# A change to a kernel

A Trainium2 kernel in Tile. Each change is traced through the code before it is run; then its result is given, and at the end why.

## The inputs

From the reference program:

~~~python
kernel_name = 'mk_perceiver_d2_seqx_r4_81c5ff'
~~~

The reference program's inputs, by name, type and shape:

~~~text
x: float32 [16, 64, 256]
ctx_1024: float32 [16, 1601, 256]
mask_BxS2_if0: int32 [16, 1601]
L0_xattn_Wk: float32 [256, 256]
L0_xattn_bk: float32 [256]
L0_xattn_Wv: float32 [256, 256]
L0_xattn_bv: float32 [256]
L0_xattn_Wq: float32 [256, 256]
L0_xattn_bq: float32 [256]
L0_xattn_Woff: float32 [80, 256]
L0_xattn_boff: float32 [80]
L0_xattn_Wo: float32 [256, 256]
L0_xattn_bo: float32 [256]
L0_attn_Wq: float32 [256, 256]
L0_attn_bq: float32 [256]
L0_attn_Wk: float32 [256, 256]
L0_attn_bk: float32 [256]
L0_attn_Wv: float32 [256, 256]
L0_attn_bv: float32 [256]
L0_attn_Wo: float32 [256, 256]
L0_attn_bo: float32 [256]
L0_attn_layerscale: float32 [256]
L0_ffn_router_scale: float32 [256]
L0_ffn_router_w: float32 [256, 8]
L0_ffn_gating_w: float32 [8, 2, 512, 256]
L0_ffn_linear_w: float32 [8, 512, 256]
L0_ffn_per_expert_scale: float32 [8]
L1_xattn_Wq: float32 [256, 1024]
L1_xattn_Wk: float32 [256, 1024]
L1_xattn_Wv: float32 [256, 1024]
L1_xattn_Wk_ip: float32 [256, 1024]
L1_xattn_Wv_ip: float32 [256, 1024]
L1_xattn_Wo: float32 [1024, 256]
L1_xattn_bo: float32 [256]
L1_attn_in_proj_w: float32 [512, 256]
L1_attn_conv_w: float32 [256, 4]
L1_attn_conv_b: float32 [256]
L1_attn_x_proj_w: float32 [33, 256]
L1_attn_A_log: float32 [256, 16]
L1_attn_D_param: float32 [256]
L1_attn_out_proj_w: float32 [256, 256]
L1_ffn_router_w: float32 [32, 256]
L1_ffn_router_bias: float32 [32]
L1_ffn_gate_w: float32 [32, 128, 256]
L1_ffn_up_w: float32 [32, 128, 256]
L1_ffn_down_w: float32 [32, 256, 128]
L1_ffn_sgate_w: float32 [512, 256]
L1_ffn_sup_w: float32 [512, 256]
L1_ffn_sdown_w: float32 [256, 512]
~~~

## The kernel

This version passes the check below. Parts that the changes do not touch are left out, as marked.

~~~python
import math
from contextlib import ExitStack
import concourse.bass as bass
import concourse.tile as tile
from concourse import mybir
from concourse._compat import with_exitstack
from concourse.masks import make_identity
F32 = mybir.dt.float32
I32 = mybir.dt.int32
AF = mybir.ActivationFunctionType
ALU = mybir.AluOpType
AX = mybir.AxisListType
PSUM = bass.MemoryType.PSUM
DRAM = bass.MemoryType.DRAM
P = 128
B, S, D = 16, 64, 256
M = 1601
KC = D // P
# ... lines 19 to 21 left out
HU = 4
APART, AFTER = 16.0, 42.0
RP = 4
E0, HID0, TOP0 = 8, 512, 2
H1, HD1, INNER, TEXT = 16, 64, 1024, 77
IMG = M - TEXT
NHP = H1 // 2
CM = IMG // P
CR = IMG - CM * P
NCH = CM + 1
NB = NCH // 4
NST, NCONV = 16, 4
E1, HID1, TOP1, HS1 = 32, 128, 4, 512
NPAIR = B * S // P
# ... lines 36 to 41 stand in the diff
BIAS_A = [("bkv", 512), ("bq", 256), ("boff", NS), ("bo", 256), ("abqkv", 768), ("abo", 256),
          ("als", 256), ("pes", E0), ("xbo", 256)]
@with_exitstack
def perceiver_kernel(ctx: ExitStack, tc: tile.TileContext, a: dict, out: bass.AP):
    nc = tc.nc
    def mk(pool, shape, tag, dtype=F32, bufs=None):
        return pool.tile(list(shape), dtype, tag=tag, name=tag, bufs=bufs)
    const = ctx.enter_context(tc.tile_pool(name="const", bufs=1))
    small = ctx.enter_context(tc.tile_pool(name="small", bufs=3))
    dram = ctx.enter_context(tc.tile_pool(name="dram", bufs=1, space=DRAM))
    ident = mk(const, [P, P], "ident")
    make_identity(nc, ident)
    x4 = mk(const, [P, NPAIR, D], "x4")
# ... lines 55 to 59 left out
    def mm(o, pairs):
        for i, (l, r) in enumerate(pairs):
            nc.tensor.matmul(o, lhsT=l, rhs=r, start=i == 0, stop=i == len(pairs) - 1)
    def layer_norm(pairs, tag):
        n = len(pairs)
        mv = mk(small, [P, n, 2], f"mv{n}")
        for i, (x, _) in enumerate(pairs):
# ... lines 67 to 74 left out
        for i, (x, o) in enumerate(pairs):
# ... lines 76 to 107 left out
    def bank():
        return mk(pmm, [P, 512], "mm")
# ... lines 110 to 117 left out
    def load(pool, tag, src, shape, bufs=None):
# ... lines 119 to 121 left out
    def normed(tiles, tag, pool):
        xn = mk(pool, [P, len(tiles), D], tag + "n", bufs=1)
        layer_norm([(x4[:, j, :], xn[:, i, :]) for i, j in enumerate(tiles)], tag)
        return xn
    def turned(xn, n, tag, pool):
        xt = mk(pool, [P, KC, n * P], tag + "t", bufs=1)
        for i in range(0, n, 2):
            m = min(2, n - i)
            tp = transposes([xn[:, i + t, k * P : (k + 1) * P] for k in range(KC) for t in range(m)])
            nc.scalar.copy(
                xt[:, :, i * P : (i + m) * P].rearrange("p k (t n) -> p k t n", n=P),
                tp[:, : KC * m, :].rearrange("p (k t) n -> p k t n", t=m),
            )
        return xt
    def biases(pool, tag, names, src):
        at, i0, o = 0, None, {}
# ... lines 138 to 147 left out
        for _ in range(n):
            next(z, None)
    def drain(z):
        for _ in z:
            pass
    def chain(gens):
        for z in gens:
            yield from z() if callable(z) else z
# ... lines 156 to 164 left out
    xw = sx.enter_context(tc.tile_pool(name="xw", bufs=1))
# ... lines 166 to 170 left out
    cvs = {}
    sgp = ExitStack()
    tc.swap_default_side()
    gp = sgp.enter_context(tc.tile_pool(name="gp", bufs=2))
# ... lines 175 to 193 left out
    nc.scalar.dma_start(out=x4, in_=a["x"].rearrange("(t p) d -> p t d", p=P))
# ... lines 195 to 197 left out
    wq = load(sp, "wq", a["wqT"].rearrange(kp, p=P), [P, KC, D], 1)
    woff = load(sp, "woff", a["woffT"].rearrange(kp, p=P), [P, KC, NS], 1)
    bqc = load(sp, "bqc", a["bq"].rearrange("(k p) -> p k", p=P), [P, KC], 1)
    qp = mk(gp, [P, NPAIR, D], "qp", bufs=1)
    wt = mk(gp, [P, NPAIR, NS, 2], "wt", bufs=1)
    ix = mk(gp, [P, NPAIR, NS], "ix", I32, bufs=1)
    qb = mk(gp, [P, NPAIR, H0], "qb", bufs=1)
# ... lines 205 to 208 left out
    for j in range(2):
        r = slice(j * S, (j + 1) * S)
        nc.gpsimd.iota(qi[r].rearrange("p (h k) -> p h k", h=H0), [[0, H0], [1, NK]], base=LEFT, channel_multiplier=1)
        nc.gpsimd.iota(hi[r].rearrange("p (h k) -> p h k", h=H0), [[M, H0], [0, NK]], base=j * M * H0, channel_multiplier=0)
    lt, sgn, la, nla, il, zl = (mk1(NPAIR, n) for n in ("lt", "sgn", "la", "nla", "il", "zl"))
    qref, hbase = mk1(NS, "qref"), mk1(NS, "hbase")
    def lengths():
# ... lines 216 to 225 left out
        pl = bank()
        dge = dg.rearrange("p (j two) -> p two j", two=2)
        for j in range(2):
            nc.tensor.matmul(pl[j * S : (j + 1) * S, :NPAIR], lhsT=ones, rhs=dge[:, j, :], start=True, stop=True)
        nc.vector.tensor_copy(lt, pl[:, :NPAIR])
# ... lines 231 to 234 left out
        nc.vector.reciprocal(il, la)
        nc.vector.tensor_scalar(zl, il, 0.0, None, ALU.mult)
        yield
# ... lines 238 to 244 stand in the diff
            pq = bank()
            mm(pq[:, :D], [(xt[:, k, t * P : (t + 1) * P], wq[:, k, :]) for k in range(KC)])
            nc.vector.tensor_tensor(qp[:, t0 + t, :], pq[:, :D], bias["bq"], ALU.add)
        qt = mk(sp, [P, KC, TOK], "qt", bufs=1)
        for e in range(KC):
            pq = bank()
            mm(pq[:, :TOK], [(wq[:, k, e * P : (e + 1) * P], xt[:, k, :]) for k in range(KC)])
            nc.vector.tensor_scalar(qt[:, e, :], pq[:, :TOK], bqc[:, e : e + 1], None, ALU.add)
# ... lines 253 to 256 left out
        for t in range(TG):
            j = t0 + t
            c = slice(j, j + 1)
            po = bank()
            mm(po[:, :NS], [(qt[:, e, t * P : (t + 1) * P], woff[:, e, :]) for e in range(KC)])
            xs, us = x_[:, t, :], u[:, t, :]
            nc.vector.tensor_tensor(xs, po[:, :NS], bias["boff"], ALU.add)
# ... lines 264 to 281 left out
        wg_ = wt[:, t0 : t0 + TG]
# ... lines 283 to 288 left out
        for t in range(TG):
            j = t0 + t
            nc.vector.tensor_scalar(wt[:, j], wt[:, j], zl[:, j : j + 1], None, ALU.add)
            nc.vector.tensor_tensor(f0[:, t, :], f0[:, t, :], hbase, ALU.add)
        nc.vector.tensor_scalar(ix[:, t0 : t0 + TG, :], f0, float(2 * HD0), None, ALU.mult)
        for t in range(TG):
            y = mk(gp, [P, D], "pr", bufs=1)
            nc.vector.tensor_tensor(
                y.rearrange("p (h d) -> p h d", d=HD0), qp[:, t0 + t, :].rearrange("p (h d) -> p h d", d=HD0),
                bias["bkv"].rearrange("p (h e) -> p h e", h=H0)[:, :, :HD0], ALU.mult,
            )
            nc.vector.tensor_reduce(qb[:, t0 + t, :], y.rearrange("p (h d) -> p h d", d=HD0), AX.X, ALU.add)
        yield
    def keys_values():
        held = kv = None
# ... lines 304 to 319 left out
        for i, (b, m0, r) in enumerate(spans):
            w = min(P, M - m0)
            cx = cxs.pop(i)
# ... lines 323 to 341 left out
    units = [(j, h0) for j in range(NPAIR) for h0 in range(0, H0, HU)]
    gts = {}
    def gather(k):
        i, half = divmod(k, 2)
        j, h0 = units[i]
        if half == 0:
# ... lines 348 to 350 left out
        c0 = h0 * NK + half * n
        ig = mk(gp, [P, n], "ig", I32, bufs=4)
        nc.vector.tensor_copy(ig, ix[:, j, c0 : c0 + n])
        for s in range(n):
            nc.gpsimd.indirect_dma_start(
                out=gf[:, (half * n + s) * 4 * HD0 : (half * n + s + 1) * 4 * HD0],
                out_offset=None,
                in_=tables[j],
                in_offset=bass.IndirectOffsetOnAxis(ap=ig[:, s : s + 1], axis=1),
            )
# ... lines 361 to 367 stand in the diff
        gt = gts.pop(i)
        w = wt[:, j, h0 * NK : h0 * NK + n, :].rearrange("p (h k) c -> p h (k c)", k=NK)
# ... lines 370 to 373 left out
        s2 = mk(gp, [P, HU, 2 * NK], "s2")
        nc.vector.tensor_reduce(s2, pr, AX.X, ALU.add)
        nc.vector.tensor_tensor(s2, s2, qb[:, j, hs].unsqueeze(2).to_broadcast([P, HU, 2 * NK]), ALU.add)
        nc.vector.tensor_tensor(s2, s2, w, ALU.mult)
        sc = mk(gp, [P, HU, NK], "sc")
        nc.vector.tensor_reduce(sc, s2.rearrange("p h (k c) -> p h k c", c=2), AX.X, ALU.add)
# ... lines 380 to 388 left out
        nc.vector.tensor_tensor(
            s2.rearrange("p h (k c) -> p h k c", c=2),
# ... lines 391 to 394 left out
        nc.vector.tensor_tensor(pr, gt[:, :, :, HD0:], s2.unsqueeze(3).to_broadcast(sh), ALU.mult)
        c4 = cv[:, h0 * HD0 : (h0 + HU) * HD0].rearrange("p (h d) -> p h d", d=HD0)
        nc.vector.tensor_reduce(c4, pr.rearrange("p h j d -> p h d j"), AX.X, ALU.add)
        nc.vector.tensor_reduce(mx, s2, AX.X, ALU.add)
# ... lines 399 to 405 left out
    def texts(tp_):
        rows = B * TEXT
        nt = (rows + P - 1) // P
        txs = [mk(tp_, [P, 4, D], "vtw", bufs=3) for _ in range(0, nt, 4)]
        for b in range(B):
            r = b * TEXT
            while r < (b + 1) * TEXT:
# ... lines 413 to 428 left out
        for c in range(nt):
# ... lines 430 to 435 left out
        for q in range(B // 4):
            for hp in range(NHP):
                if hp % 4 == 0:
                    kt = mk(tp_, [P, 4, n4], "kts", bufs=2)
                pk = bank()
                mm(pk[:, :n4], [(wkt[:, k, hp * P : (hp + 1) * P], tt[:, k, q * n4 : (q + 1) * n4]) for k in range(KC)])
                nc.scalar.copy(kt[:, hp % 4, :], pk[:, :n4])
                if hp % 4 == 3:
                    for i in range(4):
                        nc.sync.dma_start(out=ktd[q * 4 + i, :, hp - 3 : hp + 1, :], in_=kt[:, :, i * TEXT : (i + 1) * TEXT])
                if hp % 2:
                    yield
        for c in range(nt):
            w = min(P, rows - c * P)
            v = mk(tp_, [P, INNER], "vtw", bufs=3)
            for h in range(2):
                pv = bank()
                mm(pv[:w], [(tt[:, k, c * P : c * P + w], wvt[:, k, h * 512 : (h + 1) * 512]) for k in range(KC)])
                nc.scalar.copy(v[:w, h * 512 : (h + 1) * 512], pv[:w])
            nc.sync.dma_start(out=vtd[c * P : c * P + w, :], in_=v[:w])
# ... lines 456 to 462 stand in the diff
        def __init__(self, pool, nt, ne, top):
            self.pool, self.nt, self.ne, self.top = pool, nt, ne, top
            self.nb = blocks_of(nt, ne, top)
            self.rank, self.mask, self.gate = (mk(pool, [P, nt, ne], t, bufs=1) for t in ("rank", "mask", "gate"))
# ... lines 467 to 470 left out
            self.col, self.tok = mk(pool, [P, P], "col", I32, bufs=1), mk(pool, [P, nt], "tok", I32, bufs=1)
            nc.gpsimd.iota(self.col, [[1, P]], base=0, channel_multiplier=0)
            nc.gpsimd.iota(self.tok, [[P, nt]], base=0, channel_multiplier=1)
        def number(self, j):
            ne = self.ne
            nc.vector.tensor_tensor_scan(self.rank[:, j, :], self.on[:, :ne], self.mask[:, j, :], 0.0, ALU.mult, ALU.add)
            nc.vector.tensor_tensor(self.rank[:, j, :], self.rank[:, j, :], self.mask[:, j, :], ALU.mult)
        def floor(self, y):
# ... lines 479 to 481 left out
            nc.vector.tensor_copy(yf, yi)
            nc.vector.tensor_tensor(y, yf, y, ALU.is_gt)
# ... lines 484 to 493 stand in the diff
            nc.vector.tensor_copy(pos.rearrange("p t e -> p (t e)"), pc)
            run_ = mk(rp, [P, nt + 1, ne], "run", bufs=1)
            nc.vector.tensor_scalar(run_[:, 0, :], on[:, :ne], 0.0, None, ALU.mult)
            for t in range(nt):
                nc.vector.tensor_tensor(run_[:, t + 1, :], pt_[:, t * ne : (t + 1) * ne], run_[:, t, :], ALU.add)
            nc.vector.tensor_tensor(pos, pos, run_[:, :nt, :], ALU.add)
            yield
            own, end, base = (mk(rp, [P, ne], t, bufs=1) for t in ("nb", "end", "base"))
            nc.vector.tensor_scalar(own, run_[:, nt, :], float(P - 1), 1.0 / P, ALU.add, ALU.mult)
            self.floor(own)
            nc.vector.tensor_tensor_scan(end, on[:, :ne], own, 0.0, ALU.mult, ALU.add)
            nc.vector.tensor_tensor(base, end, own, ALU.subtract)
            nc.vector.scalar_tensor_tensor(pos, base.unsqueeze(1).to_broadcast(sh), float(P), pos, ALU.mult, ALU.add)
            sl, bk, self.w = (mk(rp, [P, top, nt], t, bufs=1) for t in ("slf", "bk", "gk"))
            tmp = mk(rp, sh, "tmp", bufs=1)
            for k in range(top):
# ... lines 510 to 512 left out
            tk, cf = mk(rp, [P, nt], "tokf", bufs=1), mk(rp, [P, P], "colf", bufs=1)
            nc.vector.tensor_copy(tk, self.tok)
            nc.vector.tensor_copy(cf, self.col)
            nc.vector.tensor_scalar(end, end, tk[:, :1], None, ALU.is_le)
            ev = mk(rp, [P, 1], "ev", bufs=1)
            nc.vector.tensor_reduce(ev, end, AX.X, ALU.add)
            nc.vector.tensor_scalar(ev, ev, float(ne - 1), None, ALU.min)
            yield
            pe = bank()
            nc.tensor.matmul(pe[:1, :nb], lhsT=ev[:nb], rhs=ident[:nb, :nb], start=True, stop=True)
            self.slot = mk(rp, [P, top, nt], "sli", I32, bufs=1)
            nc.vector.tensor_copy(self.slot, sl)
            nc.vector.tensor_scalar(bk, sl, 1.0 / P, None, ALU.mult)
            self.floor(bk)
            nc.vector.scalar_tensor_tensor(sl, bk, -float(P), sl, ALU.mult, ALU.add)
            self.expert = mk(rp, [1, nb], "evr", I32, bufs=1)
# ... lines 529 to 545 stand in the diff
            for k in range(top):
                nc.vector.scalar_tensor_tensor(tmp, self.rank, float(k + 1), self.gate, ALU.is_equal, ALU.mult)
                nc.vector.tensor_reduce(self.w[:, k, :].unsqueeze(2), tmp, AX.X, ALU.add)
    def combine(ep, tb, t0, yd, done, ahead=5):
        jobs = [(t, k) for t in range(tb.nt) for k in range(tb.top)]
        ys = {}
        def fetch(i):
            if i < len(jobs):
                t, k = jobs[i]
                y = ys[i] = mk(ep, [P, D], "yk", bufs=ahead + 1)
                nc.gpsimd.indirect_dma_start(
                    out=y, out_offset=None, in_=yd,
                    in_offset=bass.IndirectOffsetOnAxis(ap=tb.slot[:, k, t : t + 1], axis=0),
                )
        for i in range(ahead):
            fetch(i)
        yield
        for i, (t, k) in enumerate(jobs):
            fetch(i + ahead)
            xs = x4[:, t0 + t, :]
            nc.vector.scalar_tensor_tensor(xs, ys.pop(i), tb.w[:, k, t : t + 1], xs, ALU.mult, ALU.add)
# ... lines 567 to 575 stand in the diff
        wo = wload(a["woT"].rearrange(kp, p=P), [P, KC, D])
# ... lines 577 to 590 stand in the diff
            nc.vector.tensor_tensor(xs, xs, bs["bo"], ALU.add)
# ... lines 592 to 618 stand in the diff
                r = slice(j * S, (j + 1) * S)
                sg = mk(lp, [P, S], "sg")
                nc.vector.tensor_scalar(sg[r], ps[r, r], 1.0 / math.sqrt(D), -math.log(S), ALU.mult, ALU.add)
# ... lines 622 to 628 stand in the diff
                    pv[:, e * P : (e + 1) * P],
                    lhsT=qkv[:, t, 2 * D + e * P : 2 * D + (e + 1) * P],
                    rhs=att[t], start=True, stop=True,
                )
            ot = mk(lp, [P, KC, P], "ct")
# ... lines 634 to 662 stand in the diff
            nc.vector.tensor_scalar(l, pr[:, :E0], ss[:, t : t + 1], 1.0 / math.sqrt(D), ALU.mult, ALU.mult)
            p = softmax_rows(l, E0, "0")
# ... lines 665 to 671 stand in the diff
            nc.vector.tensor_tensor(c, p, m, ALU.mult)
            rn = mk(lp, [P, 1], "rn")
            rz = mk(lp, [P, 1], "rz")
# ... lines 675 to 679 left out
            yield
        if tb is not None:
            return
# ... lines 683 to 709 stand in the diff
            held = (e, act, lin)
        second(*held)
        yield
    def gelus(lp, tb):
        nh = HID0 // 2
        xs, st = {}, {}
        def fetch(i):
            if i >= tb.nb:
                return
            if i % 4 == 0:
                m = min(4, tb.nb - i)
                st["ev"] = mk(lp, [1, 4], "ev4", I32, bufs=2)
                nc.vector.tensor_copy(st["ev"][:, :m], tb.expert[:, i : i + m])
            x = mk(lp, [P, D], "xb", bufs=2)
            nc.gpsimd.indirect_dma_start(
                out=x, out_offset=None, in_=x0d, in_offset=bass.IndirectOffsetOnAxis(ap=tb.row[:, i : i + 1], axis=0)
            )
            v = nc.sync.value_load(st["ev"][0:1, i % 4 : i % 4 + 1], min_val=0, max_val=E0 - 1)
            w = []
            for hf in range(2):
                w.append(load(lp, "w", a["gate0"][bass.ds(v, 1), hf].rearrange("o (k p) i h -> p (o k) i h", p=P), [P, KC, 2, nh], 5))
            w.append(load(lp, "w", a["lin0"][bass.ds(v, 1)].rearrange("o (c p) d -> p (o c) d", p=P), [P, HID0 // P, D], 5))
            xs[i] = (x, w)
        def turn(i):
# ... lines 734 to 746 stand in the diff
        fetch(1)
        yield
        turn(0)
        held = None
        for i in range(tb.nb):
            xt, w = st.pop(i)
            act = mk(lp, [P, HID0 // P, P], "bact", bufs=2)
            for hf in range(2):
                ph = bank().rearrange("p (c i n) -> p c i n", c=2, i=2)
                for c in range(2):
                    for h in range(2):
                        mm(ph[:, c, h, :], [(w[hf][:, k, h, c * P : (c + 1) * P], xt[:, k, :]) for k in range(KC)])
# ... lines 759 to 763 left out
                gl = mk(lp, [P, 2, P], "gl")
                nc.scalar.activation(gl, ph[:, :, 0, :], AF.Gelu_apprx_tanh)
                nc.vector.tensor_tensor(act[:, 2 * hf : 2 * hf + 2, :], gl, ph[:, :, 1, :], ALU.mult)
# ... lines 767 to 771 left out
    class Cross:
        def __init__(self, xc):
# ... lines 774 to 777 left out
            self.xn, self.pe = {}, {}
# ... lines 779 to 787 left out
        def text_loads(self, b):
            if b >= B:
                return
            self.kt[b] = load(self.xp, "kt", ktd[b], [P, NHP, TEXT], 1)
# ... lines 792 to 796 left out
        def turn(self, b):
# ... lines 798 to 800 left out
            ct = self.ctx[b] = mk(self.xc, [P, KC, NCH * P], "cT", bufs=1)
# ... lines 802 to 813 left out
        def queries(self, t, part):
# ... lines 815 to 820 left out
            else:
                xt = self.xn.pop(t)
# ... lines 823 to 848 left out
        def text_turn(self, b, h):
            if b >= B:
                return
            if h == 0:
                self.ptt[b] = mk(self.xp, [P, NHP, P], "ptt", bufs=2)
            pe = self.pe.pop((b, h))
            tp = transposes([pe[:, i, :] for i in range(4)], TEXT)
            nc.scalar.copy(self.ptt[b][:TEXT, h * 4 : h * 4 + 4, :], tp[:TEXT])
        def fold(self, n):
            if n >= B * NHP:
                return
            b, hp = divmod(n, NHP)
            w = self.w[b, hp // 4]
            rhs = qbds[b // 2 % 2][:, hp, b % 2].rearrange("p h q -> p (h q)")
            pf = bank()
            for k in range(KC):
                nc.tensor.matmul(pf[:, k * P : (k + 1) * P], lhsT=w[:, hp % 4, k * P : (k + 1) * P], rhs=rhs,
# ... lines 866 to 868 left out
        def out(self, n):
            if n < 0:
                return
            b, hp = divmod(n, NHP)
            t, bb = divmod(b, 2)
            if t not in self.yt:
                self.yt[t] = mk(self.xp, [P, NHP, 2, S], "yt", bufs=2)
            ot = self.ot.pop(n)
            py = bank()
            for h in range(2):
                r = slice(h * HD1, (h + 1) * HD1)
                cols = slice(hp * P + h * HD1, hp * P + (h + 1) * HD1)
                mm(py[r, :S], [(self.vt[b][:TEXT, cols], self.ptt[b][:TEXT, hp, r])]
                   + [(wvi[:, k, cols], ot[:, k, r]) for k in range(KC)])
            nc.scalar.copy(self.yt[t][:, hp, bb, :], py[:, :S])
        def project(self, t):
            if t < 0:
                return
            yt = self.yt.pop(t)
            po = bank()
            for q4 in range(2):
                w = load(xw, "wq", a["xwo"][q4 * 512 : (q4 + 1) * 512, :].rearrange("(c p) d -> p c d", p=P), [P, 4, D], 2)
                for c in range(4):
                    nc.tensor.matmul(
                        po[:, :D], lhsT=yt[:, q4 * 4 + c].rearrange("p b q -> p (b q)"), rhs=w[:, c, :],
                        start=q4 + c == 0, stop=q4 * 4 + c == NHP - 1,
                    )
            xs = x4[:, t, :]
            nc.vector.tensor_tensor(xs, xs, xbo, ALU.add)
            nc.vector.tensor_tensor(xs, po[:, :D], xs, ALU.add)
        def product(self, n, part, po):
            b = n // NHP
            pt, cn = pts[n % 2], self.cn[b]
            for c in range(part * 4, part * 4 + 4):
                w = P if c < CM else CR
                nc.tensor.matmul(po, lhsT=pt[:w, c, :], rhs=cn[:w, c, :], start=c == 0, stop=c == NCH - 1)
        def turn_out(self, n):
            if n < 0:
                return
            os_ = self.os.pop(n)
# ... lines 909 to 915 stand in the diff
            last = B * NHP
            live = n < last
            old = 0 <= n - 1 < last
            if live:
                ct, qf = self.ctx[b], self.qf.pop(n)
                mp_ = mk(self.xp, [P, NB, P], "mp", bufs=1)
                st = []
            for i in range(NB):
                if live:
                    s = big().rearrange("p (c n) -> p c n", n=P)
                    for c in range(4):
                        j = (i * 4 + c) * P
                        mm(s[:, c, :], [(ct[:, k, j : j + P], qf[:, k, :]) for k in range(KC)])
                    st.append(s)
                if live:
                    nc.vector.tensor_reduce(mp_[:, i, :], s.rearrange("p c n -> p n c"), AX.X, ALU.max)
                    if i:
# ... lines 933 to 938 stand in the diff
                self.out(n - 2)
            if hp == NHP - 1:
                self.turn(b + 1)
            if old:
                po = bank()[:, : D + 1]
                self.product(n - 1, 0, po)
            if live:
                tm = bank()
# ... lines 947 to 949 left out
            if mid is not None:
                next(mid, None)
            tick(4.3)
            if old:
                self.product(n - 1, 1, po)
            if live:
                mb = bank()
# ... lines 957 to 961 left out
            if live:
# ... lines 963 to 967 left out
                    nc.vector.tensor_tensor(o, st[i][:, :m, :], mc.to_broadcast([P, m, P]), ALU.subtract)
                    nc.scalar.activation(o, o, AF.Exp)
# ... lines 970 to 975 stand in the diff
                nc.vector.reciprocal(rc, po[:, D:])
                os_ = self.os[n - 1] = mk(self.xp, [P, D], "os", bufs=1)
                nc.vector.tensor_scalar(os_, po[:, :D], rc, None, ALU.mult)
            if hp == 0:
                self.weights(b, 1)
                self.text_loads(b + 1)
            if hp == 1 and b >= 1:
                self.loads(b + 1)
            if hp == 4:
                self.weights(b + 1, 0)
            if bb == 1 and hp in (0, 1, 2):
                self.queries(t + 1, hp)
            if hp == 3:
                self.text(b + 1, 0)
            elif hp == 4:
                self.text(b + 1, 1)
                self.text_turn(b + 1, 0)
            elif hp == 5:
                self.text_turn(b + 1, 1)
            if bb == 0 and hp == 2:
                self.project(t - 1)
            if side is not None:
                next(side, None)
            tick(4.3)
# ... lines 1000 to 1020 left out
    NS2 = TOK // S
    rows_d = [mk(dram, [NR, TOK], f"rows{g}") for g in range(NG)]
    class Ssm:
        def __init__(self, mp):
# ... lines 1025 to 1028 left out
            self.cw = load(mp, "cw", a["mconv"].rearrange(kp, p=P), [P, KC, NCONV])
# ... lines 1030 to 1036 left out
        def group(self, g, wide=None):
            mp, w_in, w_xp, w_out, cw, cb, dp, al = (
                self.mp, self.w_in, self.w_xp, self.w_out, self.cw, self.cb, self.dp, self.al)
            tiles = range(g * TG, (g + 1) * TG)
            sh = [P, KC, TOK]
            xn = normed(tiles, "m", mp)
            yield
            xt = turned(xn, TG, "m", mp)
# ... lines 1045 to 1112 left out
            for n in range(NST):
                i = n - n % 2
                pb, pc = bc[i]
# ... lines 1116 to 1132 left out
            for t in range(TG):
                po = bank()
# ... lines 1135 to 1141 left out
    class Route:
# ... lines 1143 to 1148 left out
        def scores(self, xt, t, mask, gate):
            rp = self.rp
# ... lines 1151 to 1173 left out
        def group(self, g):
            xn = normed(range(g * TG, (g + 1) * TG), "m", self.mp)
            nc.sync.dma_start(out=xnd[g * TOK : (g + 1) * TOK, :].rearrange("(t p) d -> p t d", p=P), in_=xn)
            yield
            xt = self.xt[:, :, g * TOK : (g + 1) * TOK]
# ... lines 1179 to 1186 left out
    def sparse(ep, tb):
        AHEAD = 5
        xb, yb = {}, {}
# ... lines 1190 to 1207 left out
        def turn(i):
# ... lines 1209 to 1212 left out
            xt = mk(ep, [P, KC, P], "xbt", bufs=3)
            nc.scalar.copy(xt, tp[:, :KC, :])
            st[i] = (xt, wg, wd)
        def hidden(i):
            xt, wg, wd = st.pop(i)
            ph = big()[:, : 2 * P].rearrange("p (i n) -> p i n", i=2)
# ... lines 1219 to 1224 left out
        def down(i):
# ... lines 1226 to 1228 left out
            po = bank()
# ... lines 1230 to 1262 left out
    def dense(tiles, ep, xt, experts, side, gw=None, routers=(), after=None, lead=0):
        nt, t0 = len(tiles), tiles[0]
# ... lines 1265 to 1268 left out
        def second(e, act, wd):
            for i in range(0, nt, 2):
                po = bank().rearrange("p (t d) -> p t d", t=2)
                for t in range(2):
                    mm(po[:, t, :], [(act[:, (i + t) * P : (i + t + 1) * P], wd)])
                if e < 0:
                    xs = x4[:, t0 + i : t0 + i + 2, :]
                    nc.vector.tensor_tensor(xs, po, xs, ALU.add)
                else:
                    for t in range(2):
                        xs = x4[:, t0 + i + t, :]
                        nc.vector.scalar_tensor_tensor(xs, po[:, t, :], gw[:, i + t, e : e + 1], xs, ALU.mult, ALU.add)
        held = None
        for e in experts:
            wg, wd = have.pop(e) if e in have else experts_part(ep, e)
            act = mk(ep, [P, nn], f"act{nt}", bufs=3)
            for c0 in range(0, nn, 384):
                cw = min(384, nn - c0)
                pg, pu = big()[:, :cw], big()[:, :cw]
                mm(pg, [(wg[:, k, 0, :], xt[:, k, c0 : c0 + cw]) for k in range(KC)])
                mm(pu, [(wg[:, k, 1, :], xt[:, k, c0 : c0 + cw]) for k in range(KC)])
                if held and c0 == 0:
                    second(*held)
                sl = mk(ep, [P, cw], f"sl{nt}", bufs=2)
                swiglu(act[:, c0 : c0 + cw], sl, pg, pu)
                if routers:
                    next(routers[0], None)
                next(side, None)
            if routers:
                drain(routers.pop(0))
            held = (e, act, wd)
            if after is not None and e == experts[1]:
                next(after)
        second(*held)
    attends = chain([(lambda i=i: attend(i)) for i in range(len(units))])
    pace = {"now": 0.0, "open": False, "gather": 0.0, "k": 0, "sub": 0, "due": {}}
    def attended():
        return pace["sub"] // 2
    def tick(us):
        pace["now"] += us
        now = pace["now"]
        k = pace["k"]
        if pace["open"] and now >= pace["gather"] and k < 2 * len(units) and k // 2 < attended() + 4:
            gather(k)
            pace["due"][k // 2] = now + AFTER
            pace["k"] = k + 1
            pace["gather"] = now + APART
        i = attended()
        if i < len(units) and pace["k"] > 2 * i + 1 and now >= pace["due"][i]:
            next(attends)
            pace["sub"] += 1
    ET = mybir.EngineType
    with tc.manual_schedule(engines={ET.PE, ET.DVE, ET.Activation}):
# ... lines 1322 to 1324 left out
            nc.gpsimd.memset(z[:, CM, :], 0.0)
        nc.sync.dma_start(out=rsc, in_=a["rscale"].rearrange("(k p) -> p k", p=P))
        nc.sync.dma_start(out=rws, in_=a["router0"].rearrange(kp, p=P))
# ... lines 1328 to 1335 stand in the diff
                run(early)
            if s == 14:
                pace["open"] = True
            tick(3.9)
            if s >= 18 and next(text, True) is None:
                tick(2.4)
            if s == 60:
                drain(text)
                stx.close()
                tc.swap_default_side()
                slp = ExitStack()
                lp = slp.enter_context(tc.tile_pool(name="lp", bufs=2))
# ... lines 1348 to 1371 stand in the diff
        while attended() < len(units):
            cr.step()
        sgp.close()
        tc.swap_default_side()
        slp = ExitStack()
# ... lines 1377 to 1387 stand in the diff
        sm_ = ExitStack()
        rp = sm_.enter_context(tc.tile_pool(name="rp", bufs=1))
        mp = sm_.enter_context(tc.tile_pool(name="mp", bufs=1))
        tc.swap_default_side()
        ssm = Ssm(mp)
        rt = Route(rp, mp)
        for g in range(NG - 1):
            side = chain([ssm.begin] * (g == 0) + [ssm.group(g), rt.group(g)] + [rt.tb.slots] * (g == NG - 2))
            while cr.n < 32 * g + 35:
                cr.step()
            while side.gi_frame and cr.n < B * NHP + 3:
                cr.step(side if g or cr.n % 2 else None, side)
            drain(side)
        while cr.n < B * NHP + 3:
            cr.step()
        sx.close()
        ep = ctx.enter_context(tc.tile_pool(name="ep", bufs=1))
        first, last = range(NTA), range(NTA, NPAIR)
        blocks = sparse(ep, rt.tb)
        side = ssm.group(NG - 1, ep)
        dense(first, ep, rt.xt, range(-(HS1 // P), 0), side, after=blocks, lead=4)
        i = 0
        for _ in blocks:
            i += 1
            if i % 2:
                next(side, None)
        drain(side)
        xn = normed(last, "g", ep)
        xt = turned(xn, NPAIR - NTA, "g", ep)
        gw = mk(ep, [P, NPAIR - NTA, E1], "gw")
        mask = mk(ep, [P, E1], "mkl")
        routers = [rt.scores(xt, t, mask, gw[:, t, :]) for t in range(NPAIR - NTA)]
        def store(t):
            if t % 2:
                nc.sync.dma_start(
                    out=out[(t - 1) * P : (t + 1) * P, :].rearrange("(t p) d -> p t d", p=P), in_=x4[:, t - 1 : t + 1, :]
                )
        side = combine(ep, rt.tb, 0, ygd, store)
        dense(last, ep, xt, range(-(HS1 // P), E1), side, gw, routers)
        drain(side)
        nc.sync.dma_start(
            out=out[NTA * P :, :].rearrange("(t p) d -> p t d", p=P), in_=x4[:, NTA:, :]
# ... lines 1430 to 1502 left out
~~~

## The check

Each version is built for the chip and then run in the instruction-level simulator with its race detector on. The run must end, and the outputs must be finite and agree with the reference within bounds. A version can fail by a data race, a semaphore race, a deadlock, NaN or inf, wrong values, a read of memory that it has not written, or a refusal by the build. The simulator fills memory that was never written with NaN and refuses most reads of bytes that still belong to an earlier tile. Tile gives a tile its slot at its first write; tiles of one tag take their slots in the order in which the code first writes them, while other ready work may be reordered; a deadlock over slots is found when the kernel is built.

## Change 1, to the kernel above

~~~diff
--- before.py
+++ after.py
@@ -36,6 +36,7 @@
 NG = 4
 TG = NPAIR // NG
 TOK = TG * P
+ND0 = 3
 NTA = NPAIR - TG
 NBA = (NTA * P * TOP1 + E1 * (P - 1)) // P
 LN_EPS = 1e-5
@@ -238,7 +239,8 @@
     def samples(g):
         t0 = g * TG
         xn = normed(range(t0, t0 + TG), "s", sp)
-        yield
+        for _ in range(4 if g else 2):
+            yield
         xt = turned(xn, TG, "s", sp)
         yield
         for t in range(TG):
@@ -361,7 +363,7 @@
     def attend(i):
         j, h0 = units[i]
         if j not in cvs:
-            cvs[j] = mk(const, [P, D], "cv", bufs=4)
+            cvs[j] = mk(const, [P, D], "cv", bufs=NPAIR - ND0)
         cv = cvs[j]
         n = HU * NK
         hs = slice(h0, h0 + HU)
@@ -456,7 +458,7 @@
             yield
     def blocks_of(nt, ne, top):
         return (nt * P * top + ne * (P - 1)) // P
-    NT0 = NPAIR // 2
+    NT0 = NPAIR - ND0
     x0d, y0d = mk(dram, [NT0 * P, D], "x0d"), mk(dram, [blocks_of(NT0, E0, TOP0) * P, D], "y0d")
     xnd, ygd = mk(dram, [NTA * P, D], "xnd"), mk(dram, [blocks_of(NTA, E1, TOP1) * P, D], "ygd")
     class Table:
@@ -484,10 +486,9 @@
             nc.vector.tensor_tensor(y, yf, y, ALU.subtract)
         def slots(self):
             rp, on, nt, ne, nb, top = self.pool, self.on, self.nt, self.ne, self.nb, self.top
-            n = nt * ne
             sh = [P, nt, ne]
             mf = self.mask.rearrange("p t e -> p (t e)")
-            pc, pt_ = bank()[:, :n], bank()[:, :n]
+            pc, pt_ = bank()[:, : nt * ne], bank()[:, : nt * ne]
             nc.tensor.matmul(pc, lhsT=self.up, rhs=mf, start=True, stop=True)
             nc.tensor.matmul(pt_, lhsT=on, rhs=mf, start=True, stop=True)
             pos = mk(rp, sh, "pos", bufs=1)
@@ -529,17 +530,18 @@
             nc.vector.tensor_copy(self.expert, pe[:1, :nb])
             yield
             po = bank()[:, :nb]
-            half = nt // 2
-            s1, s2 = [P, half, P], [P, half, nb]
-            for q in range(2 * top):
-                k, t = q // 2, slice(q % 2 * half, (q % 2 + 1) * half)
-                hp, hb = mk(rp, s1, "hp", bufs=1), mk(rp, s2, "hb", bufs=1)
+            w = 2 if nt % 3 else 3
+            parts = [(k, t, min(w, nt - t)) for k in range(top) for t in range(0, nt, w)]
+            for q, (k, t, n) in enumerate(parts):
+                s1, s2, t = [P, n, P], [P, n, nb], slice(t, t + n)
+                hp, hb = mk(rp, [P, w, P], "hp", bufs=1)[:, :n], mk(rp, [P, w, nb], "hb", bufs=1)[:, :n]
                 nc.vector.tensor_tensor(hp, cf.unsqueeze(1).to_broadcast(s1), sl[:, k, t].unsqueeze(2).to_broadcast(s1), ALU.is_equal)
                 nc.vector.tensor_tensor(hb, cf[:, :nb].unsqueeze(1).to_broadcast(s2), bk[:, k, t].unsqueeze(2).to_broadcast(s2), ALU.is_equal)
                 nc.vector.tensor_tensor(hb, hb, tk[:, t].unsqueeze(2).to_broadcast(s2), ALU.mult)
                 yield
-                for i in range(half):
-                    nc.tensor.matmul(po, lhsT=hp[:, i, :], rhs=hb[:, i, :], start=q + i == 0, stop=q + i == 2 * top + half - 2)
+                for i in range(n):
+                    nc.tensor.matmul(po, lhsT=hp[:, i, :], rhs=hb[:, i, :], start=q + i == 0,
+                                     stop=q + 1 == len(parts) and i + 1 == n)
             self.row = mk(rp, [P, nb], "row", I32, bufs=1)
             nc.vector.tensor_copy(self.row, po)
             yield
@@ -567,9 +569,10 @@
             if k + 1 == tb.top:
                 done(t)
             yield
-    def middle(g, lp, tb=None):
-        tiles = range(g * TG, (g + 1) * TG)
-        xg = x4[:, g * TG : (g + 1) * TG, :]
+    def middle(t0, nt, lp, tb=None):
+        tiles = range(t0, t0 + nt)
+        tok = nt * P
+        xg = x4[:, t0 : t0 + nt, :]
         def wload(src, shape):
             return load(lp, "w", src, shape, 4 if tb is None else 5)
         bs = biases(lp, "lbias", ("bo", "abqkv", "abo", "als", "pes"), a["bias_a"])
@@ -577,14 +580,14 @@
         aw2 = [wload(a["awqkvT"].rearrange(kp, p=P)[:, :, c0 : c0 + n], [P, KC, n]) for c0, n in ((0, 2 * D), (2 * D, D))]
         awo = wload(a["awoT"].rearrange(kp, p=P), [P, KC, D])
         cts = []
-        for t in range(TG):
-            cv = cvs.pop(g * TG + t)
+        for t in range(nt):
+            cv = cvs.pop(t0 + t)
             tp = transposes([cv[:, k * P : (k + 1) * P] for k in range(KC)])
             ct = mk(lp, [P, KC, P], "ct")
             nc.scalar.copy(ct, tp[:, :KC, :])
             cts.append(ct)
         yield
-        for t in range(TG):
+        for t in range(nt):
             po = bank()
             mm(po[:, :D], [(cts[t][:, k, :], wo[:, k, :]) for k in range(KC)])
             xs = xg[:, t, :]
@@ -592,27 +595,27 @@
             nc.vector.tensor_tensor(xs, po[:, :D], xs, ALU.add)
         xn = normed(tiles, "x", lp)
         yield
-        xt = turned(xn, TG, "x", lp)
-        yield
-        qkv = mk(lp, [P, TG, 3 * D], "qkv", bufs=1)
-        for t in range(TG):
+        xt = turned(xn, nt, "x", lp)
+        yield
+        qkv = mk(lp, [P, nt, 3 * D], "qkv", bufs=1)
+        for t in range(nt):
             cols = slice(t * P, (t + 1) * P)
             for i, (c0, n) in enumerate(((0, 2 * D), (2 * D, D))):
                 pq = bank()
                 mm(pq[:, :n], [(xt[:, k, cols], aw2[i][:, k, :]) for k in range(KC)])
                 nc.vector.tensor_tensor(qkv[:, t, c0 : c0 + n], pq[:, :n], bs["abqkv"][:, c0 : c0 + n], ALU.add)
             yield
-        qk = [qkv[:, t, i * D : (i + 1) * D] for t in range(TG) for i in range(2)]
+        qk = [qkv[:, t, i * D : (i + 1) * D] for t in range(nt) for i in range(2)]
         layer_norm([(x, x) for x in qk], "qk")
         yield
         qkts = []
-        for t in range(TG):
+        for t in range(nt):
             tp = transposes([qk[2 * t + i][:, k * P : (k + 1) * P] for i in range(2) for k in range(KC)])
             qkt = mk(lp, [P, 4, P], "qkt")
             nc.scalar.copy(qkt, tp)
             qkts.append(qkt)
         yield
-        for t in range(TG):
+        for t in range(nt):
             ps = bank()
             mm(ps[:, :P], [(qkts[t][:, 2 + k, :], qkts[t][:, k, :]) for k in range(KC)])
             for j in range(2):
@@ -622,7 +625,7 @@
                 nc.scalar.activation(att[t][r, r], sg[r], AF.Sigmoid)
         yield
         ots = []
-        for t in range(TG):
+        for t in range(nt):
             pv = bank()
             for e in range(KC):
                 nc.tensor.matmul(
@@ -634,29 +637,30 @@
             nc.scalar.copy(ot.rearrange("p k n -> p (k n)"), pv[:, : KC * P])
             ots.append(ot)
         yield
-        for t in range(TG):
+        for t in range(nt):
             pp = bank()
             mm(pp[:, :D], [(ots[t][:, e, :], awo[:, e, :]) for e in range(KC)])
             y = mk(lp, [P, D], "y")
             nc.vector.tensor_tensor(y, pp[:, :D], bs["abo"], ALU.add)
             nc.vector.tensor_tensor(y, y, bs["als"], ALU.mult)
             nc.vector.tensor_tensor(xg[:, t, :], xg[:, t, :], y, ALU.add)
+        yield
         xn = normed(tiles, "x", lp)
         if tb is not None:
-            q0 = (tiles[0] - NT0) * P
-            nc.sync.dma_start(out=x0d[q0 : q0 + TOK, :].rearrange("(t p) d -> p t d", p=P), in_=xn)
-        yield
-        xt = turned(xn, TG, "x", lp)
-        ss = mk(lp, [P, TG], "ss")
-        for t in range(TG):
+            q0 = (t0 - ND0) * P
+            nc.sync.dma_start(out=x0d[q0 : q0 + tok, :].rearrange("(t p) d -> p t d", p=P), in_=xn)
+        yield
+        xt = turned(xn, nt, "x", lp)
+        ss = mk(lp, [P, nt], "ss")
+        for t in range(nt):
             y = mk(lp, [P, D], "y")
             nc.scalar.activation(y, xn[:, t, :], AF.Square, accum_out=ss[:, t : t + 1])
         nc.vector.tensor_scalar(ss, ss, 1.0 / D, 1e-6, ALU.mult, ALU.add)
         nc.scalar.activation(ss, ss, AF.Sqrt)
         nc.vector.reciprocal(ss, ss)
         yield
-        cw = mk(lp, [P, TG, E0], "cw")
-        for t in range(TG):
+        cw = mk(lp, [P, nt, E0], "cw")
+        for t in range(nt):
             pr = bank()
             mm(pr[:, :E0], [(xt[:, k, t * P : (t + 1) * P], rws[:, k, :]) for k in range(KC)])
             l = mk(lp, [P, E0], "lg")
@@ -665,7 +669,7 @@
             m = ranks(lp, l, E0, tri0, TOP0, "0")
             c = cw[:, t, :]
             if tb is not None:
-                j = tiles[t] - NT0
+                j = tiles[t] - ND0
                 c = tb.gate[:, j, :]
                 nc.vector.tensor_copy(tb.mask[:, j, :], m)
                 tb.number(j)
@@ -683,27 +687,27 @@
         nh = HID0 // 2
         held = None
         def second(e, act, lin):
-            po = bank().rearrange("p (t d) -> p t d", t=TG)
-            for t in range(TG):
+            po = bank()[:, : nt * D].rearrange("p (t d) -> p t d", t=nt)
+            for t in range(nt):
                 mm(po[:, t, :], [(act[:, c, t * P : (t + 1) * P], lin[:, c, :]) for c in range(HID0 // P)])
                 nc.vector.scalar_tensor_tensor(
                     xg[:, t, :], po[:, t, :], cw[:, t, e : e + 1], xg[:, t, :], ALU.mult, ALU.add
                 )
         for e in range(E0):
-            act = mk(lp, [P, HID0 // P, TOK], "act")
+            act = mk(lp, [P, HID0 // P, tok], "act")
             lin = None
             for hf in range(2):
                 wg = wload(a["gate0"][e, hf].rearrange("(k p) i h -> p k i h", p=P), [P, KC, 2, nh])
                 if hf:
                     lin = wload(a["lin0"][e].rearrange("(c p) d -> p c d", p=P), [P, HID0 // P, D])
                 for c in range(nh // P):
-                    ph = bank().rearrange("p (i n) -> p i n", i=2)
+                    ph = bank()[:, : 2 * tok].rearrange("p (i n) -> p i n", i=2)
                     for i in range(2):
                         mm(ph[:, i, :], [(wg[:, k, i, c * P : (c + 1) * P], xt[:, k, :]) for k in range(KC)])
                     if held and hf * 2 + c == 1:
                         second(*held)
                         held = None
-                    gl = mk(lp, [P, TOK], "gl")
+                    gl = mk(lp, [P, tok], "gl")
                     nc.scalar.activation(gl, ph[:, 0, :], AF.Gelu_apprx_tanh)
                     nc.vector.tensor_tensor(act[:, hf * 2 + c, :], gl, ph[:, 1, :], ALU.mult)
                     yield
@@ -734,13 +738,13 @@
             if i < tb.nb:
                 x, w = xs.pop(i)
                 tp = transposes([x[:, k * P : (k + 1) * P] for k in range(KC)])
-                xt = mk(lp, [P, KC, P], "xbt", bufs=2)
+                xt = mk(lp, [P, KC, P], "ct")
                 nc.scalar.copy(xt, tp[:, :KC, :])
                 st[i] = (xt, w)
         def second(i, act, lin):
             po = bank()
             mm(po[:, :D], [(act[:, c, :], lin[:, c, :]) for c in range(HID0 // P)])
-            y = mk(lp, [P, D], "yb", bufs=2)
+            y = mk(lp, [P, D], "y")
             nc.scalar.copy(y, po[:, :D])
             nc.scalar.dma_start(out=y0d[i * P : (i + 1) * P, :], in_=y)
         fetch(0)
@@ -909,7 +913,7 @@
             tp = transposes([os_[:, k * P : (k + 1) * P] for k in range(KC)])
             ot = self.ot[n] = mk(self.xp, [P, KC, P], "ot", bufs=2)
             nc.scalar.copy(ot, tp[:, :KC, :])
-        def step(self, side=None, mid=None):
+        def step(self, side=None, mid=None, more=None, late=None):
             n = self.n
             b, hp = divmod(n, NHP)
             t, bb = divmod(b, 2)
@@ -933,6 +937,8 @@
                         nc.vector.tensor_tensor(mp_[:, 0, :], mp_[:, 0, :], mp_[:, i, :], ALU.max)
                 if i == 1 and n - 2 < last:
                     self.turn_out(n - 2)
+                if i == 1 and more is not None:
+                    next(more, None)
                 if i == 0:
                     tick(4.3)
             if n - 2 < last:
@@ -970,6 +976,8 @@
                 o = pt[:CR, CM, :]
                 nc.vector.tensor_tensor(o, st[-1][:CR, 3, :], mc[:CR, 0, :], ALU.subtract)
                 nc.scalar.activation(o, o, AF.Exp)
+            if late is not None:
+                next(late, None)
             if old:
                 self.product(n - 1, 2, po)
                 rc = mk(small, [P, 1], "xrc")
@@ -1328,8 +1336,19 @@
         xbo = biases(const, "xbo", ("xbo",), a["bias_a"])["xbo"]
         kv = keys_values()
         early = chain([lengths()] + [samples(g) for g in range(NG)])
-        lp = mids = None
+        lp = None
+        mids = [lambda: middle(0, TG, lp), lambda: middle(TG, ND0 - TG, lp)]
+        need = [TG * 4, ND0 * 4]
         text = texts(tpp)
+        def mid():
+            if mids and attended() >= need[0]:
+                if callable(mids[0]):
+                    mids[0] = mids[0]()
+                if next(mids[0], True) is None:
+                    tick(2.4)
+                else:
+                    mids.pop(0)
+                    need.pop(0)
         for s in range(B * 7 + 1):
             run(kv)
             if s >= 1:
@@ -1348,24 +1367,18 @@
                 tc.swap_default_side()
                 for k in range(KC):
                     nc.vector.tensor_scalar(rws[:, k, :], rws[:, k, :], rsc[:, k : k + 1], None, ALU.mult)
-            if lp and attended() >= 8:
-                mids = mids or middle(0, lp)
-                if next(mids, True) is None:
-                    tick(2.4)
+            if lp:
+                mid()
         drain(kv)
         skv.close()
-        while attended() < 8:
-            tick(2.4)
-        for _ in mids or middle(0, lp):
-            tick(2.4)
-        while attended() < 16:
-            tick(2.4)
         wvi = load(xw, "wvi", a["xwvi"].rearrange(kp, p=P), [P, KC, INNER])
         xc = sx.enter_context(tc.tile_pool(name="xc", bufs=1))
         cr = Cross(xc)
         cr.loads(0)
-        for _ in middle(1, lp):
-            tick(2.4)
+        while mids:
+            if attended() < need[0]:
+                tick(2.4)
+            mid()
         slp.close()
         xp = sx.enter_context(tc.tile_pool(name="xp", bufs=1))
         drain(cr.begin(xp))
@@ -1377,11 +1390,10 @@
         lp = slp.enter_context(tc.tile_pool(name="lp2", bufs=2))
         tc.swap_default_side()
         tb0 = Table(lp, NT0, E0, TOP0)
-        side = chain([middle(NG // 2, lp, tb0), middle(NG // 2 + 1, lp, tb0), tb0.slots, lambda: gelus(lp, tb0), lambda: combine(lp, tb0, NT0, y0d, lambda t: None, 1)])
-        while cr.n < 4 * 16 - 8:
-            cr.step(side, side)
-            for _ in range(1 + cr.n % 2):
-                next(side, None)
+        side = chain([middle(t0, min(TG, NPAIR - t0), lp, tb0) for t0 in range(ND0, NPAIR, TG)]
+                     + [tb0.slots, lambda: gelus(lp, tb0), lambda: combine(lp, tb0, ND0, y0d, lambda t: None, 1)])
+        while side.gi_frame and cr.n < NHP * 2 * ND0 - 8:
+            cr.step(side, side, side, side)
         drain(side)
         slp.close()
         tc.swap_default_side()
~~~

### Trace

1. The hunks in order.
 - `ND0 = 3`: new constant, beside NPAIR = 16·64/128 = 8, TG = 2, TOK = 256, NTA = 6.
 - `samples`: extra empty yields after `normed`.
 - `attend`: tag `cv` in `const` goes from 4 to 5 slots.
 - `NT0` goes from 4 to 5; the sizes of `x0d`, `y0d` and `Table` follow.
 - `slots`: `n` dropped from the counts; one-hot loop rebuilt on `parts`; tags `hp`, `hb`, one PSUM group `po`.
 - `combine` untouched; `middle(t0, nt, ...)` generalised, with one more yield.
 - `gelus`: tags `xbt`, `yb` become `ct`, `y`.
 - `step`: new call points `more` and `late`.
 - Driver: `mids`/`need`/`mid()`, then a `side` chain starting at ND0 and a loop bound of 8·2·3−8 = 40.

2. `samples`. The yields emit nothing, so only the program position of later writes moves. Can `gather` name `ix` before it is written? Group 0 gains one trip, and each later group three. `run(early)` is called from s=1 and the gathers open at s=14. Unit 8, the first to need group 1, is gather k=16, at least 16·16 = 256 µs after opening. Group 3 is needed at k=48. Some of the yields of `lengths` and `samples` are left out, so the exact trip is not printed; one trip for group 0 is the only tight shift.

3. `cv`. With `need = [8, 12]`, there are four units per pair: pair j starts at unit 4j. Five slots hold j=0..4; j=5 (unit 20) takes the slot of cv 0, j=6 (unit 24) that of cv 1, j=7 (unit 28) that of cv 2. PE, DVE and ACT keep program order, so could unit 20 be written before `tp = transposes([cv...` reads cv 0? The reads are in the first segment of `middle(0, 2)`, which starts once `attended() >= 8` and `lp` exists (s=60). From s=14 to s=60 about 46·3.9 + 34·2.4 = 261 µs pass, at most nine units at 32 µs each. So cv 0 and cv 1 are read well before unit 20.

4. cv 2 is read by `middle(2, 1)`. `middle(0, 2)` has about 47 yields, one per `mid()`, and ends in the `while mids` loop; the second then starts there too, below 28. After all of `attend`, j=3..7 occupy five slots and are popped by the later middles. No cycle.

5. `mid()`. `mids[0]` is a lambda reading `lp` when called; it becomes a generator, which is not callable. `next(..., True)` gives None on a yield and True at exhaustion, then both lists pop. In the final loop, `tick(2.4)` runs while units are missing, so `attended()` rises. It ends before `slp.close()` and before `lp` is rebound to `lp2`.

6. `middle` with nt=1. Tiles: 0-1, 2; then `range(3, 8, 2)` gives 3-4, 5-6, 7. `turned` has m = min(2, 1) = 1: two transposes, `tp[:, :2, :]`, rearranged with t=1, matching `xt[:, :, 0:128]`. `po` is `bank()[:, :256]` with t=1; `ph` is 256 columns with i=2. Tags `xn`, `xt`, `qkv`, `act`, `gl`, `cw`, `ss` now carry two shapes; slots of one tag take the largest, and `w` already mixes 512 and 1024 elements. `layer_norm` with one tile uses the `mv1` tag, tiny. Each group of matmuls still starts with `start=i == 0` and stays in one bank.

7. Rows. q0 = (t0−3)·128: 0, 256, 512 with lengths 256, 256, 128, covering all 640 rows of `x0d` = NT0·128. `j = tiles[t] - ND0` runs 0..4, filling `mask`, `gate` and `rank` of five columns before `tb0.slots`. `combine` writes `x4[:, 3 + t]`, t=0..4. The indices agree.

8. `slots`, nt=5, top=2. nb = (1280+1016)//128 = 17. w = 2 since 5%3 = 2; parts are t=0,2,4 with n=2,2,1 for each k: six parts. First trip: q=0, i=0 gives `start`; i=1 and later q give False. Last trip: q=5, n=1, i=0 gives `stop`. For `rt.tb`, nt=6: w=3, four parts for each two ranks, eight in all, as half=3 gave. With n=1 only `[:, :1]` of `hp` and `hb` is written and read. The tuple evaluates `slice(t, t + n)` before t is rebound. Whether left-out lines 510-512 use the old `n` is not printed.

9. `gelus`. `ct` has the pool's two slots, and the older one has had its last matmul earlier in PE order. `y` in `second` is a `[P, D]` tile, written by ACT and stored by DMA; two slots as `yb` had. `ev4` for i=16 has m = min(4, 1) = 1. All 17 blocks are written into `y0d` of 17·128 rows.

10. `more` and `late`: can extra side steps exhaust PSUM slots? At `late`, `step` holds `po` until product part 2; the side may take `ph` and second's `po`, or `pc` and `pt_`: three banks. At the existing `mid` point the same `po` is held with the same side segments. At `more`, `po` is not yet taken, and the reduce of s for i=1 has been issued. The accumulating `po` of `slots` already spanned whole steps. No larger simultaneous set appears.

11. Does Cross read x4 of tile 3 too early? `self.queries(t + 1, hp)` runs at bb=1, hp 0..2: for tile 3 that is t=2, n=40. The loop stops at 40 and `drain(side)` follows, so normally this closes. But `while attended() < len(units): cr.step()` has no bound. With about 20 units attended at Cross start, 12 remain; three printed ticks give 12.9 µs per step, and a gather about every 17 µs, so about 2.7 steps per unit: about 32 steps. That is under 40, with a margin of several steps by estimate.

12. Space. `const` grows 1 KiB (one `[P, 256]` fp32). In `lp2`, dropping `xbt` (2·1 KiB) and `yb` (2·1 KiB) frees 4 KiB; table growth is some hundred bytes. DRAM growth is harmless. The total cannot be formed. New operands are SBUF and PSUM slices for PE, DVE and ACT; GpSimd gets no PSUM, which the Trainium skill forbids it.

13. Weighing: no certain fault. The riskiest new access is the query read of tile 3 against the side chain, held by the bound of 40 and `drain(side)` and by the estimate in step 11. A crossing there would give wrong values. The forecast is a pass.

Verdict before the run: it passes the check (chance of passing: 82 in 100).

### Result

The version passed the check.

## Why change 1 passed

A near version deadlocked:

~~~text
DeadlockException: Deadlock detected!
Tile cn_10048 (needed by I-10049, InstMemset from kernel.py::787) is waiting for a slot of tag 'cn' (without tag= or offset=, a tile's tag is its name) of pool 'xc' (bufs=2); all of that tag's slots are held by cn_7928, cn_8986.
Tile vt_9929 (needed by I-9930, InstDMACopy from kernel.py::797) is waiting for a slot of tag 'vt' (without tag= or offset=, a tile's tag is its name) of pool 'xp' (bufs=2); all of that tag's slots are held by vt_7809, vt_8856.
[cut]
~~~

From that version to this one:

~~~diff
--- before.py
+++ after.py
@@ -364,5 +364,5 @@
         j, h0 = units[i]
         if j not in cvs:
-            cvs[j] = mk(const, [P, D], "cv", bufs=4)
+            cvs[j] = mk(const, [P, D], "cv", bufs=NPAIR - ND0)
         cv = cvs[j]
         n = HU * NK
@@ -739,5 +739,5 @@
                 x, w = xs.pop(i)
                 tp = transposes([x[:, k * P : (k + 1) * P] for k in range(KC)])
-                xt = mk(lp, [P, KC, P], "xbt", bufs=2)
+                xt = mk(lp, [P, KC, P], "ct")
                 nc.scalar.copy(xt, tp[:, :KC, :])
                 st[i] = (xt, w)
@@ -745,5 +745,5 @@
             po = bank()
             mm(po[:, :D], [(act[:, c, :], lin[:, c, :]) for c in range(HID0 // P)])
-            y = mk(lp, [P, D], "yb", bufs=2)
+            y = mk(lp, [P, D], "y")
             nc.scalar.copy(y, po[:, :D])
             nc.scalar.dma_start(out=y0d[i * P : (i + 1) * P, :], in_=y)
~~~

The place most easily broken is the `cv` tag. `attended()` must reach 32 units before `sgp.close()`, and only afterwards is the `side` chain run whose `middle(3, 2)`, `middle(5, 2)` and `middle(7, 1)` pop pairs 3 to 7. Five `cv` tiles are therefore live together, and `bufs=NPAIR - ND0` gives 8 − 3 = 5 slots. Pairs 5, 6 and 7 reuse the slots of cv 0, 1 and 2, whose transposes in `middle(0, TG, lp)` and `middle(TG, ND0 - TG, lp)` are issued before `Cross` steps begin.

In the near version `bufs=4` leaves pair 7 waiting for cv 3, which is read only in `middle(3, 2)`, later in program order. `manual_schedule` fixes the order of PE, DVE and Activation, so DVE would stop at pair 7's first write, and PE, which needs DVE's results in the `Cross` steps between, would never reach the transposes of cv 3 that free the slot. The printed message names `cn` and `vt` of `Cross`, not `cv`, and is cut. These are likely the tiles stuck behind that stall. The `ct` and `y` hunks keep two slots, so they do not explain it. The deciding rule comes from the code and the slot rule of the check: where the engine that writes the new tile is in fixed order and the old tile's readers depend on its later work, those readers must be issued before a reuse of the slot is needed.

On a chip. No chip run of this version is shown, and a pass in the simulator leaves that open.

The trace in hindsight. Step 4 decided it: five `cv` tiles for j=3..7 in five slots, with cv 2 read before unit 28; step 3 did the same for cv 0 and 1. Step 13 ranked the query read of tile 3 first; the near version's run shows the slot count was the live danger. The recounts hold: 47 yields for nt=2, 17 blocks, six parts, bound 40. The pass settles the doubts about slots, PSUM and space for this build, and the step 11 estimate of 32 steps did not lead to wrong values. Step 2 (yields of `lengths` and `samples`), step 8 (the old `n`), step 9 (loop of `gelus`) and step 10 (PSUM slot count) rested on left-out lines; steps 3, 4 and 11 rested on time estimates.

To carry over. When a change moves the split between tiles consumed early and tiles consumed after a long loop, count how many tiles of the producing tag stay unread at the loop's end and compare that with `bufs`, since engines in fixed order cannot reach the later readers.
